# A change to a kernel

A Trainium2 kernel in Tile. Each change is traced through the code before it is run; then its result is given, and at the end why.

## The inputs

From the reference program:

~~~python
kernel_name = 'mk_conv_seq_d2_conv_nhwc96_6575f0'
~~~

The reference program's inputs, by name, type and shape:

~~~text
x: float32 [4, 128, 96, 96]
L0_conv_g_w: float32 [64, 128]
L0_conv_g_b: float32 [64]
L0_conv_theta_w: float32 [64, 128]
L0_conv_theta_b: float32 [64]
L0_conv_phi_w: float32 [64, 128]
L0_conv_phi_b: float32 [64]
L0_conv_W_w: float32 [128, 64]
L0_conv_W_b: float32 [128]
L0_conv_bn_gamma: float32 [128]
L0_conv_bn_beta: float32 [128]
L0_conv_bn_mean: float32 [128]
L0_conv_bn_var: float32 [128]
L1_conv_g_w: float32 [64, 128]
L1_conv_g_b: float32 [64]
L1_conv_theta_w: float32 [64, 128]
L1_conv_theta_b: float32 [64]
L1_conv_phi_w: float32 [64, 128]
L1_conv_phi_b: float32 [64]
L1_conv_W_w: float32 [128, 64]
L1_conv_W_b: float32 [128]
L1_conv_bn_gamma: float32 [128]
L1_conv_bn_beta: float32 [128]
L1_conv_bn_mean: float32 [128]
L1_conv_bn_var: float32 [128]
~~~

## The kernel

This version passes the check below. Parts that the changes do not touch are left out, as marked.

~~~python
from contextlib import ExitStack
import concourse.bass as bass
import concourse.tile as tile
from concourse import mybir
from concourse.bass import ts
from concourse.masks import make_identity
from concourse._compat import with_exitstack
F32 = mybir.dt.float32
I32 = mybir.dt.int32
AF = mybir.ActivationFunctionType
ALU = mybir.AluOpType
AX = mybir.AxisListType
PSUM = bass.MemoryType.PSUM
P = 128
B, C, CI, H, W = 4, 128, 64, 96, 96
HW = H * W
NK = (H // 2) * (W // 2)
QT = 512
NQ = HW // QT
KT = 128
NKT = NK // KT
GT = 6
CC = 4 * W
# ... lines 24 to 28 left out
PT = 2 * QT
NP = HW // PT
KB = 2
NB = NKT // KB
FIRST = 7
NU = 4
UB = 3
UN = 4 * W
UK = UN // 4
TB = NKT // 2
STEPS = (8, 9, 11, 12, 14, 17, 20, 23)
THETAS = 6
ALONE = (1, 10)
LOADS = (4, 12)
# ... lines 43 to 49 stand in the diff
NORM, PROJECT = (1, 11), (3, 13)
PREPARE = (1, 4, 10)
SQ = 32
EXPS = 5
WARM = (5, 3)
CYCLE = 2 * NB
ORDER = ((0, 0), (1, 0), (0, 1), (2, 0), (1, 1), (3, 0), (2, 1), (3, 1))
# ... lines 57 to 62 stand in the diff
    nc = tc.nc
    const = ctx.enter_context(tc.tile_pool(name="const", bufs=1))
    prep = ctx.enter_context(tc.tile_pool(name="prep", bufs=1))
    xp = ctx.enter_context(tc.tile_pool(name="xp", bufs=3))
    kvp = ctx.enter_context(tc.tile_pool(name="kvp", bufs=2))
    work = ctx.enter_context(tc.tile_pool(name="work", bufs=2))
    rowp = ctx.enter_context(
        tc.tile_pool(name="rowp", bufs=2, space=bass.MemoryType.DRAM)
    )
    ps_sc = ctx.enter_context(tc.tile_pool(name="ps_sc", bufs=2, space=PSUM))
    ps_av = ctx.enter_context(tc.tile_pool(name="ps_av", bufs=1, space=PSUM))
    ps_misc = ctx.enter_context(tc.tile_pool(name="ps_misc", bufs=2, space=PSUM))
# ... lines 75 to 77 left out
    ident = const.tile([P, P], F32, name="ident")
    make_identity(nc, ident)
    eps = const.tile([P, 1], F32, name="eps")
    nc.vector.memset(eps, BN_EPS)
    nshift = const.tile([P, 1], F32, name="nshift")
    nc.vector.memset(nshift, -SHIFT)
    ones = const.tile([P, CI], F32, name="ones")
    nc.vector.memset(ones, 1.0)
    extra = len(ORDER) * NP + 1
    notes = const.tile([P, extra + 2, 2], F32, name="notes")
    nc.vector.memset(notes, 0.0)
    square_rows = const.tile([SQ, P], F32, name="square_rows")
    stage = const.tile([P, NK], F32, name="stage")
    pooled = const.tile([P, UB * UK], F32, name="pooled")
    pooled_g = const.tile([P, 2, UB * UK], F32, name="pooled_g")
    sums = [const.tile([P, 2, UN], F32, name=f"sums_{i}") for i in range(2)]
    parts = const.tile([P, SQ], F32, name="parts")
    nc.vector.memset(parts, 1.0)
    limits = const.tile([P, 2], F32, name="limits")
    for i, limit in enumerate((SUM_MAX, 1.0 / SUM_MIN)):
# ... lines 98 to 101 left out
    def slice_of(n):
        used[0] += n
        return spare[:, used[0] - n : used[0]]
    def load_part(b, xt, i, n):
        src = x[b].rearrange("c h w -> c (h w)")
        nc.sync.dma_start(out=xt[:, ts(i, HW // n)], in_=src[:, ts(i, HW // n)])
    def load_x(b, n=6):
        xt = new_x(b)
        for i in range(n):
            load_part(b, xt, i, n)
        return xt
    def as_row(src):
        return src.rearrange("(o c) -> o c", o=1)
    def transposed(src, rows, cols, name, ps=None):
        if ps is None:
            ps = ps_misc.tile([P, QT], F32, tag="misc", name=f"{name}_ps")
        nc.tensor.transpose(ps[:cols, :rows], src, ident[:rows, :rows])
        t = const.tile([cols, rows], F32, name=name)
        nc.vector.tensor_copy(t, ps[:cols, :rows])
        return t
    def turned(dst, src):
        squares = [(i, j) for i in range(src.shape[0] // SQ) for j in range(src.shape[1] // SQ)]
        def step(some):
            for i, j in some:
                nc.vector.transpose(dst[ts(j, SQ), ts(i, SQ)], src[ts(i, SQ), ts(j, SQ)])
        return [lambda n=n: step(squares[n : n + 4]) for n in range(0, len(squares), 4)]
    class Layer:
        def __init__(self, l, p):
            self.l, self.p, self.col = l, p, {}
        def load_gphi(self, engines):
            self.gphi_nat = prep.tile([2 * CI, C], F32, tag="gphi_nat", name=f"gphi_nat_{self.l}")
            for i, key in enumerate(("g", "phi")):
                engines[i].dma_start(out=self.gphi_nat[ts(i, CI), :], in_=self.p[f"{key}_w"])
        def load_theta(self, engine):
            self.theta_nat = prep.tile([CI, C], F32, tag="theta_nat", name=f"theta_nat_{self.l}")
            engine.dma_start(out=self.theta_nat, in_=self.p["theta_w"])
        def load_W(self, engine):
            self.W_nat = slice_of(CI)
            engine.dma_start(out=self.W_nat, in_=self.p["W_w"])
            self.g_b = slice_of(CI)
            engine.dma_start(out=self.g_b, in_=self.p["g_b"].partition_broadcast(C))
        def make_std(self):
            self.std = prep.tile([C, 1], F32, name=f"std_{self.l}")
            nc.scalar.activation(self.std, self.col["bn_var"], AF.Sqrt, bias=eps)
        def make_gphi(self):
# ... lines 147 to 154 stand in the diff
        def steps_gphi(self):
            self.gphi = const.tile([C, 2 * CI], F32, name=f"gphiT_{self.l}")
            return turned(self.gphi, self.gphi_nat)
        def steps_mixed(self):
            low, high = slice(0, CI), slice(CI, P)
            g, phi = slice(0, CI), slice(CI, 2 * CI)
            m = self.mixed = const.tile([P, 7, CI], F32, name=f"mixed_{self.l}")
            w, theta = self.gphi, self.theta
            sub, add = nc.vector.tensor_sub, nc.vector.tensor_add
            def crossed():
                nc.scalar.copy(m[low, 3, :], theta[high])
                nc.scalar.copy(m[high, 1:3, :], w[low].rearrange("p (i c) -> p i c", i=2))
                nc.scalar.copy(m[high, 5, :], theta[low])
            def lower():
# ... lines 169 to 174 left out
            def upper():
                for i in (1, 2):
                    sub(m[high, i, :], m[high, i, :], w[high, phi])
                sub(m[high, 3, :], w[high, g], w[high, phi])
                sub(m[high, 4, :], w[high, g], theta[high])
                sub(m[high, 5, :], m[high, 5, :], theta[high])
            def crossed_again():
                nc.scalar.copy(m[high, 6, :], m[low, 6, :])
                nc.scalar.copy(m[low, 0, :], m[high, 0, :])
            def last():
                add(m[high, 6, :], m[high, 6, :], w[high, phi])
            return [crossed, lower, upper, crossed_again, last]
        def steps_theta(self):
# ... lines 188 to 242 stand in the diff
            self.begin("scale")
            ps = self.pss[0][:, :2]
            for h in range(2):
                nc.tensor.matmul(
                    ps[ts(h, CI), :], lhsT=ones[:CI, :], rhs=self.total[:CI, :],
                    start=True, stop=True,
                )
            nc.vector.reciprocal(self.alpha, ps)
# ... lines 251 to 259 stand in the diff
            def step():
                self.begin(f"half_{k}")
# ... lines 262 to 268 stand in the diff
                    own, other = self.own(l)
                    nc.vector.scalar_tensor_tensor(
                        self.V[other, :], self.pss[l][other, :CI], -0.5, ident[other, other],
                        op0=ALU.mult, op1=ALU.add,
                    )
# ... lines 274 to 279 stand in the diff
                        own, other = self.own(l)
                        Xt, V = self.X[l][other, :], self.V[other, :]
                        rows, lhsT, rhs = ((own, Xt, V), (other, V, Xt))[first]
                        nc.tensor.matmul(
                            self.pss[1 - l][rows, cols], lhsT=lhsT, rhs=rhs, start=True, stop=True
                        )
                for l in range(2):
                    nc.scalar.activation(
                        self.X[l], self.pss[1 - l][:, cols], AF.Identity, scale=2.0 * c
                    )
            return step
        def product(self, name, rhs, take):
            def step():
                self.begin(name)
# ... lines 294 to 321 stand in the diff
                self.square, rest, big, rest, op0=ALU.mult, op1=ALU.mult
            )
            nc.vector.tensor_reduce(self.total[:, :1], self.square, AX.X, ALU.add)
            nc.vector.tensor_scalar(
                notes[:, extra, :1], self.total[:, :1], self.own_alpha,
                SUM_MAX / RESIDUAL / big, ALU.mult, ALU.mult,
# ... lines 328 to 335 stand in the diff
                )
        def steps(self):
            low, todo = NEWTON_LOW, []
            for k in range(NEWTON):
# ... lines 340 to 363 stand in the diff
        nc.vector.memset(rows, 0.0)
        for i, (w, key) in enumerate(wanted):
            n = w.p[key].shape[0]
            engine.dma_start(
                out=rows[i : i + 1, :].rearrange("o (h n) -> o h n", n=n),
                in_=as_row(w.p[key]).unsqueeze(1).to_broadcast([1, C // n, n]),
            )
        def make():
            cols = const.tile([C, SQ], F32, name=f"cols_{name}")
            for step in turned(cols, rows):
                step()
            for i, (w, key) in enumerate(wanted):
                w.col[key] = cols[:, i : i + 1]
        return make
    def two_banks(name):
        return [ps_misc.tile([P, QT], F32, tag="misc", name=f"{name}_{i}") for i in range(2)]
    def crosswise(part, take):
        def half(step):
            for c in range(2):
                for i in range(2):
                    out, lhsT, rhs = part(i, ts(i ^ step, CI), c)
                    nc.tensor.matmul(out, lhsT=lhsT, rhs=rhs, start=step == 0, stop=step == 1)
        return (lambda: half(0)), (lambda: half(1)), take
    class Block:
        def __init__(self, xt, w, store, name):
            self.xt, self.w, self.store, self.name = xt, w, store, name
            self.whole, self.gphi = False, stage
        def begin_keys(self):
# ... lines 392 to 395 left out
            if not self.whole:
                self.thetas = rowp.tile([P, HW // 2], F32, tag="thetas", name=f"thetas_{name}")
        def keys_of(self, k, c, h):
            if self.whole:
# ... lines 400 to 404 left out
        def chunk(self, k, rows):
            first, height, left, width = ((0, 8, 0, 64), (8, 8, 0, 64), (0, 16, 64, 32))[k % 3]
# ... lines 407 to 417 left out
        def products(self, k, ps, upper=True, lower=True):
# ... lines 419 to 421 left out
            cols = slice(0 if upper else QT // 2, QT if lower else QT // 2)
# ... lines 423 to 477 left out
        def square(self, i, k):
# ... lines 479 to 484 left out
    class Unit:
# ... lines 486 to 497 left out
        def pixels(self, j, rows):
            halves = self.blk.xt[rows, :].rearrange("p (c n) -> p c n", c=2)
# ... lines 500 to 528 left out
        def both(self, *some):
            self.pss = two_banks(f"unit_ps_{self.name}")
            self.A, self.B = (ps[:, :UN] for ps in self.pss)
            for c in range(2):
                for bank, (lhsT, rhs) in zip(self.pss, some):
                    nc.tensor.matmul(
                        bank[ts(c, CI), :UN], lhsT=lhsT, rhs=rhs[:, c, :], start=True, stop=True
                    )
# ... lines 537 to 550 left out
        def split_sum(self):
            for i in range(2):
                cols = ts(i, UN // 2)
                nc.scalar.copy(self.s[:, 5, cols], self.pss[i][:, cols])
        def second(self):
# ... lines 556 to 597 left out
        def sixth_sum(self):
            bias = self.blk.w.col["theta_b"]
# ... lines 600 to 612 left out
        def seventh_sum(self):
            bias = self.blk.w.col["theta_b"]
# ... lines 615 to 629 left out
        def pool(self, side, j, i):
            to = pooled if side else pooled_g[:, self.u % 2, :]
            nc.vector.tensor_reduce(
                to[:, ts(j, UK)].rearrange("p (h w) -> p h w", w=W // 2),
                self.s[:, i, :].rearrange("p (h a w b) -> p h w a b", a=2, b=2, w=W // 2),
                AX.XY,
                ALU.max,
            )
        def pools(self):
# ... lines 639 to 642 left out
            ] + (
                [(23, lambda: self.square(0)), (24, lambda: self.square(1))] if self.u % 2 else []
            ) + ([(23, self.centring), (26, self.spread)] if self.u == 0 else [(24, self.spread)])
        def centring(self):
            centre = self.blk.centre
            nc.vector.tensor_reduce(centre[:CI, :], pooled[:CI, :], AX.X, ALU.add)
            nc.vector.tensor_scalar(
                centre[:CI, :], centre[:CI, :], -1.0 / (UB * UK), None, ALU.mult
            )
        def spread(self):
            src = pooled.rearrange("p (b k) -> p b k", k=32)
            planes = self.blk.planes().rearrange("p i (t k) -> p i t k", k=KT)
            if self.u == 0:
                nc.scalar.copy(self.blk.centre[CI:, :], self.blk.centre[:CI, :])
            dst = planes[:, :, :, ts(self.u, 32)]
            nc.scalar.activation(dst[:, 0], src, AF.Identity, bias=self.blk.centre)
            for h in range(2):
                nc.scalar.copy(dst[ts(1 - h, CI), 1], dst[ts(h, CI), 0])
        def mix(self):
            self.pss = two_banks(f"mix_ps_{self.name}")
            for c in range(2):
# ... lines 664 to 670 stand in the diff
            self.mixed_g = stage[:, 2 * UN : 2 * UN + 2 * UB * UK]
            for side in range(2):
                nc.scalar.copy(
                    self.mixed_g[:, ts(side, UB * UK)], self.pss[side][:, : UB * UK]
                )
        def square(self, c):
            src = self.mixed_g[ts(c, CI), :].rearrange("p (b k) -> p b k", k=32)
            for i in range(CI // 32):
                nc.vector.transpose(
                    self.blk.gT[ts(self.u - 1 + c, 32), :, ts(i, 32)], src[ts(i, 32)]
                )
    class Pair:
        def __init__(self, blk, p, number):
            self.blk, self.p, self.number = blk, p, number
            self.name = f"{blk.name}_{p}"
# ... lines 686 to 691 stand in the diff
            return full.rearrange("p (r n) -> p r n", r=2)[:, :, ts(self.p, QT)]
        def theta(self, ps):
            for h in range(2):
                nc.tensor.matmul(
                    ps[ts(h, CI), :], lhsT=self.blk.w.theta,
                    rhs=self.runs(self.blk.xt)[:, h, :], start=True, stop=True,
                )
        def load_theta(self):
            self.th = work.tile([P, QT], F32, tag="theta", name=f"theta_{self.name}", bufs=2)
            nc.sync.dma_start(out=self.th, in_=self.blk.thetas[:, ts(self.p, QT)])
        def theta_alone(self):
            pss = two_banks(f"theta_ps_{self.name}")
            def make():
                for c in range(2):
                    for r in range(2):
                        nc.tensor.matmul(
                            pss[r][ts(c, CI), :], lhsT=self.blk.w.theta[ts(r, CI), :],
                            rhs=self.runs(self.blk.xt)[ts(r, CI), c, :],
# ... lines 710 to 715 left out
        def take_theta(self, ps):
            if self.number == 2:
                self.th = slice_of(QT)
            else:
                self.th = work.tile([P, QT], F32, tag="theta", name=f"theta_{self.name}", bufs=2)
            nc.scalar.activation(self.th, ps, AF.Identity, bias=self.blk.w.col["theta_b"])
        def scores(self, k, rowwise=False):
            ps = ps_sc.tile([P, PT], F32, tag="sc", name=f"sc_{self.name}_{k}")
# ... lines 724 to 739 left out
        def values(self, k):
# ... lines 741 to 750 left out
            if k == NKT - 1 and not self.last:
                self.halves = work.tile([P, PT], F32, tag="halves", name=f"halves_{self.name}")
                nc.scalar.copy(self.halves, self.av)
        def last_denominators(self):
            n = QT // 2
            self.rc = self.sum[:, :QT]
            own, other = self.rc[:, :n], self.rc[:, n:]
# ... lines 758 to 769 left out
            for k in range(n // P):
                cols = ts(k, P)
# ... lines 772 to 779 left out
        def folds(self):
            low, high, n = slice(0, CI), slice(CI, P), QT // 2
            quads = [(i, i ^ 1, i % 2) for i in range(P // SQ)]
            folded = lambda: self.sum[:, :n]
            def cross():
                self.turned = work.tile(
# ... lines 786 to 789 left out
            def add():
                for h in range(2):
                    nc.gpsimd.dma_start(
                        out=self.turned[ts(h, CI)], in_=self.sum[ts(h, CI), ts(h, QT)],
                        accum_op=ALU.add,
# ... lines 795 to 800 left out
            def add_again():
                for i, j, k in quads:
                    nc.gpsimd.dma_start(
                        out=folded()[ts(i, SQ)], in_=self.turned[ts(i, SQ), ts(k, n)],
                        accum_op=ALU.add,
                    )
            def turn():
                turned, m = self.turned[:, :n], n // SQ
# ... lines 809 to 812 left out
                both = work.tile([P, 2, SQ], F32, tag="both", name=f"both_{self.name}", bufs=1)
# ... lines 814 to 831 left out
        def turn(self, h):
            if h == 0:
                self.turned = work.tile(
# ... lines 835 to 837 left out
            nc.vector.tensor_reduce(
                parts[:, ts(h, QT // SQ)],
                self.turned.rearrange("p (b k) -> p b k", k=SQ), AX.X, ALU.add,
            )
        def invert(self):
            four = square_rows.rearrange("p (k q) -> p k q", q=SQ)
            both = work.tile([P, 2, SQ], F32, tag="both", name=f"both_{self.name}", bufs=1)[:SQ]
            for k in range(P // SQ):
                nc.vector.transpose(four[:, k, :], parts[ts(k, SQ), :])
            nc.vector.tensor_reduce(
                both[:, 0, :], four.rearrange("p k q -> p q k"), AX.X, ALU.add
            )
            nc.vector.reciprocal(both[:, 1, :], both[:, 0, :])
            nc.vector.tensor_reduce(notes[:SQ, self.number, :], both, AX.X, ALU.add)
            self.rc = self.halves[:, QT:]
            rows = stage[CI : CI + 4, : QT // 2]
            nc.sync.dma_start(
                out=rows.rearrange("r (b k) -> r b k", k=SQ), in_=both[:, 1, :]
            )
            for i in range(4):
                nc.sync.dma_start(
                    out=self.rc[ts(i // 2, CI), ts(i % 2, QT // 2)],
                    in_=rows[i : i + 1, :].unsqueeze(1).to_broadcast([1, CI, QT // 2]),
                )
        def add_halves(self):
            self.y = self.halves[:, :QT]
            if self.number < late:
                nc.gpsimd.dma_start(out=self.y, in_=self.halves[:, QT:], accum_op=ALU.add)
            else:
                nc.vector.tensor_add(self.y, self.y, self.halves[:, QT:])
        def normalise(self):
            nc.vector.tensor_mul(self.y, self.y, self.rc)
        def multiply(self):
            self.pss = two_banks(f"W_ps_{self.name}")
            n = QT // 2
            if self.folded:
# ... lines 874 to 905 stand in the diff
                        out=here[CI:, :, ts(c, n)],
                        in_=self.y[ts(c, CI), :].rearrange("p (h n) -> p h n", h=2),
                        accum_op=ALU.add,
                    )
            elif self.number < late:
                for h in range(2):
                    nc.scalar.activation(
                        self.halves[:, ts(h, QT)], self.pss[h], AF.Identity,
                        bias=self.blk.w.shift,
                    )
                nc.gpsimd.dma_start(
                    out=here, in_=self.halves.rearrange("p (r n) -> p r n", r=2),
                    accum_op=ALU.add,
                )
            else:
                for h in range(2):
                    dst = here[:, h, :]
                    nc.vector.scalar_tensor_tensor(
                        dst, self.pss[h], self.blk.w.shift, dst, op0=ALU.add, op1=ALU.add
                    )
                self.put()
        def put(self):
            if self.blk.store is not None:
                nc.sync.dma_start(out=self.runs(self.blk.store), in_=self.runs(self.blk.xt))
        def finish(self, check, result):
            n = QT // 2
            good = check()
            y = work.tile([P, PT], F32, tag="halves", name=f"halves_{self.name}")
            for i in range(2):
                rows = [slice(r, r + 1) for r in range(2)] if i == 0 else [slice(0, 2)]
                for r in rows:
                    here = [t.rearrange("p (r n) -> p r n", r=2)[:, r, ts(i, n)] for t in (y, self.av)]
                    rc = self.rc[:, ts(i, n)].unsqueeze(1).to_broadcast([P, r.stop - r.start, n])
                    nc.vector.tensor_mul(*here, rc)
            last = ps_sc.tile([P, PT], F32, tag="sc", name=f"W_ps_{self.name}")
            pss = [[last[:, ts(h, QT)] for h in range(2)], two_banks(f"W_ps_{self.name}")]
            def part(full, i):
                return self.runs(full)[:, :, ts(i, n)]
            nc.tensor.matmul(
                pss[1][1][:, :n], lhsT=ident, rhs=part(self.blk.xt, 1)[:, 1, :],
                start=True, stop=False,
            )
            for i in range(2):
                for r in range(2):
                    for c in range(2):
# ... lines 951 to 957 stand in the diff
            result(good)
            for i in range(2):
                here = part(self.blk.xt, i)
                for h in range(2):
                    dst, ps = here[:, h, :], pss[i][h][:, :n]
                    if i and h:
                        nc.scalar.activation(dst, ps, AF.Identity, bias=self.blk.w.shift)
                    else:
                        nc.vector.scalar_tensor_tensor(
                            dst, ps, self.blk.w.shift, dst, op0=ALU.add, op1=ALU.add
                        )
                nc.sync.dma_start(out=part(self.blk.store, i), in_=here)
    def thetas(both):
        pss = two_banks(f"theta_ps_{both[0].name}")
        def part(i, rows, c):
            pair = both[i]
            return (
                pss[i][ts(c, CI), :], pair.blk.w.theta[rows, :],
                pair.runs(pair.blk.xt[rows, :])[:, c, :],
            )
        def take():
            for i in range(2):
                both[i].take_theta(pss[i])
        return crosswise(part, take)
    ws = [Layer(l, p) for l, p in enumerate(layers)]
    ws[0].load_gphi((nc.scalar, nc.sync))
    xs = {0: load_x(0, 12)}
    ws[0].load_theta(nc.scalar)
    first_cols = columns(
        [(ws[0], "theta_b"), (ws[0], "bn_var"), (ws[1], "bn_var")], "first", nc.scalar,
# ... lines 988 to 990 left out
    rest = ("bn_gamma", "bn_beta", "bn_mean", "W_b")
    other_cols = columns(
        [(w, key) for w in ws for key in rest] + [(ws[1], "theta_b")], "other", nc.sync
# ... lines 994 to 1002 left out
    def begin(n):
        blocks[n].begin_keys()
# ... lines 1005 to 1007 left out
    total = len(pairs) * NB
# ... lines 1009 to 1017 left out
    for step in ws[0].steps_theta():
# ... lines 1019 to 1023 left out
    for j in range(1, FIRST):
# ... lines 1025 to 1037 left out
        for i, k in {2: [(0, 0)], 3: [(0, 1)], 4: [(0, 2)], 5: [(0, 3)], 6: [(1, 0), (1, 1)]}.get(j, []):
            b0.square(i, k)
        if j == 1:
            for w in ws:
# ... lines 1042 to 1044 left out
    after = {8: [other_cols]}
    def then(t, step):
        after[t] = after.get(t, []) + [step]
    fold = Fold()
    made = {}
    def part(w, what, i):
        if i == 0:
            made[w.l, what] = getattr(w, f"steps_{what}")()
        made[w.l, what][i]()
    def parts_of(w, what, times):
        for i, t in enumerate(times):
# ... lines 1056 to 1076 stand in the diff
    def later(t, step):
        tails.setdefault(t, []).append(step)
    for n in range(1, len(blocks)):
        first = (n - 1) * NP * NB // CYCLE * CYCLE
        later(first, lambda n=n: set_x(n))
        later(first + STEPS[3], lambda n=n: begin(n))
        for u in range(NU):
            unit, cycle = Unit(blocks[n], u), first + u * CYCLE
            units[n, u] = unit
            for i, t in enumerate(STEPS):
                assert cycle + t not in stages
                stages[cycle + t] = (unit, i)
            for i, step in unit.build() + unit.pools():
                later(cycle + i, step)
    for n in range(1, len(blocks)):
        for u in (1, 3):
            mixes[(n - 1) * NP * NB // CYCLE * CYCLE + u * CYCLE + MIX] = (n, u)
    loads = {
        6 * CYCLE + 7 + i // 2 * CYCLE + i % 2 * 7: (2, i) for i in range(6)
    } | {
        14 * CYCLE + 14 + (i + 1) // 2 * CYCLE - i % 2 * 7: (3, i) for i in range(6)
    }
    ends = {
        1: (1,), total - 3: (NKT - 8,), total - 2: (NKT - 7,), total - 1: (NKT - 6, NKT - 5),
        total: range(NKT - 4, NKT),
    }
    def is_free(t):
        q, s = 2 * (t // CYCLE), t % CYCLE
        return not (
# ... lines 1106 to 1131 stand in the diff
        even, odd = pairs[q : q + 2] if t < total else (None, None)
        first, second, take = None, *pending
        pending = (None, None)
        if t == 1:
            first = lambda: pairs[0].values(0)
        unit, stage_of = stages.get(t, (None, None))
        assert unit is None or (t not in keys and second is None)
        if t in keys:
            n, i = keys[t]
            first, *pending = blocks[n].chunks(i)
        elif unit:
            first, take = unit.steps[stage_of]
            second = unit.split_rest if stage_of == 0 else None
        elif t in mixes:
            second, take = units[mixes[t]].mix, units[mixes[t]].take_mix
        elif t == THETAS:
            first, *pending = thetas(pairs[1:3])
        elif 0 < q < NP - 1 and s in ALONE:
            second, take = pairs[q + 1 + ALONE.index(s)].theta_alone()
        elif t == total - 1:
            second, take = even.multiply, even.add
        elif gone and s in PROJECT:
# ... lines 1154 to 1162 stand in the diff
                gone = pairs[q - 2 : q]
            if s == 0 and q < late:
                for pair, at in zip((even, odd), FOLDS):
                    for i, step in zip(at, pair.folds()):
                        later(t + i, step)
            for i, at in enumerate(LOADS):
                if s == at and NP - 1 <= q < len(pairs) - 1 - i:
                    pairs[q + 1 + i].load_theta()
            if q == late and s == DRAIN:
                nc.gpsimd.drain()
            if t in loads:
                b, i = loads[t]
# ... lines 1175 to 1177 left out
        for i in range(KB):
            if t < total:
                pairs[now].scores(j * KB + i, rowwise=stage_of == 0 and i == 1)
            if i == 0 and first:
                first()
        if second:
            second()
        for i in range(KB):
            if t < total:
                pairs[now].add_up(j * KB + i)
            if i == (stage_of == 0) and take:
                take()
        if t < 2:
            b0.batch(FIRST - 2 + t)
        if t - 2 in keys and t < NB:
            b0.batch(keys[t - 2][1])
        if t:
            before, j = divmod(t - 1, NB)
            for k in ends.get(t, range(j * KB, (j + 1) * KB)):
                pairs[before].values(k)
        if t < total:
# ... lines 1199 to 1204 stand in the diff
                sooner = q == late and i == 0
                if sooner and s in (SOON, SOON + 1):
                    pair.turn(s - SOON)
                if s == (SOON + 2 if sooner else HALVES[i]):
                    pair.add_halves()
                if sooner and s == SOON + 2:
# ... lines 1211 to 1217 stand in the diff
        for i, k in squares.get(t, []):
            b0.square(i, k)
        for step in tails.pop(t, []):
            step()
        for step in after.pop(t, []):
            step()
    assert not after and not tails
    good = const.tile([P, 2], F32, name="good")
    def check():
        ps = ps_sc.tile([P, PT], F32, tag="sc", name="good_ps")[:1, :1]
        nc.vector.tensor_reduce(good, notes.rearrange("p n w -> p w n"), AX.X, ALU.add)
# ... lines 1229 to 1238 left out
def general_blocks(ctx: ExitStack, tc: tile.TileContext, x: bass.AP, layers, out: bass.AP):
    nc = tc.nc
    const = ctx.enter_context(tc.tile_pool(name="const", bufs=1))
    prep = ctx.enter_context(tc.tile_pool(name="prep", bufs=2))
    xp = ctx.enter_context(tc.tile_pool(name="xp", bufs=2))
    yp = ctx.enter_context(tc.tile_pool(name="yp", bufs=1))
    kvp = ctx.enter_context(tc.tile_pool(name="kvp", bufs=2))
    work = ctx.enter_context(tc.tile_pool(name="work", bufs=3))
# ... lines 1247 to 1249 left out
    ps_misc = ctx.enter_context(tc.tile_pool(name="ps_misc", bufs=1, space=PSUM))
    ident = const.tile([P, P], F32, name="ident")
    make_identity(nc, ident)
    eps = const.tile([P, 1], F32, name="eps")
    nc.vector.memset(eps, BN_EPS)
    def load_x(b):
        xt = xp.tile([C, HW], F32, tag="x", name=f"x_{b}")
        src = x[b].rearrange("c h w -> c (h w)")
# ... lines 1258 to 1268 left out
        ps = ps_misc.tile([P, QT], F32, tag="misc", name=f"{name}_ps")
# ... lines 1270 to 1273 left out
    def load_layer(l, p):
        w = {}
        for name, pair in (("theta", ("theta", "theta")), ("gphi", ("g", "phi"))):
            nat = prep.tile([2 * CI, C], F32, tag="wnat", name=f"{name}_nat_{l}")
            bias = const.tile([2 * CI, 1], F32, name=f"{name}_b_{l}")
# ... lines 1279 to 1289 left out
        nc.scalar.activation(std, var, AF.Sqrt, bias=eps)
        inv = const.tile([C, 1], F32, name=f"inv_{l}")
        nc.vector.reciprocal(inv, std)
        nc.vector.tensor_mul(inv, inv, gamma)
        shift = const.tile([C, 1], F32, name=f"shift_{l}")
        nc.vector.tensor_sub(shift, W_b, mean)
        nc.vector.scalar_tensor_tensor(shift, shift, inv, beta, op0=ALU.mult, op1=ALU.add)
        w["shift"] = shift
        W_nat = prep.tile([C, CI], F32, tag="Wnat", name=f"W_nat_{l}")
        nc.gpsimd.dma_start(out=W_nat, in_=p["W_w"])
        W_bn = prep.tile([C, CI], F32, tag="Wbn", name=f"W_bn_{l}")
# ... lines 1301 to 1344 left out
    def stage1(xt, w, phis, name):
# ... lines 1346 to 1349 left out
            ps = ps_misc.tile([P, QT], F32, tag="misc", name=f"theta_ps_{name}")
            nc.tensor.matmul(ps, lhsT=w["theta"], rhs=xt, start=True, stop=True)
            nc.scalar.activation(th, ps, AF.Identity, bias=w["theta_b"])
        def pair(a, c):
# ... lines 1354 to 1371 left out
            ps = ps_misc.tile([P, QT], F32, tag="misc", name=f"m_ps_{name}")
# ... lines 1373 to 1375 left out
        steps = {0: theta}
# ... lines 1377 to 1381 left out
        steps[n] = negmax
        steps[n + 2] = row
        return th, steps
    def finish(av, xt, w, dst, store, name):
# ... lines 1386 to 1392 left out
            ps = ps_misc.tile([P, QT], F32, tag="misc", name=f"W_ps_{name}")
            nc.tensor.matmul(ps, lhsT=w["W"], rhs=y, start=True, stop=True)
# ... lines 1395 to 1399 left out
        steps = {i: (lambda i=i: recip(i)) for i in range(QT // P)}
# ... lines 1401 to 1428 left out
    def block(xt, w, yt, store, name):
        gphi, phi1, gT = keys_and_values(xt, w, name)
        phis = (phi1, gphi)
        th, first = stage1(xt[:, ts(0, QT)], w, phis, f"{name}_0")
        run(first)
        ending = {}
        for i in range(NQ):
# ... lines 1436 to 1438 left out
            if i + 1 < NQ:
                nxt, steps = stage1(xt[:, ts(i + 1, QT)], w, phis, f"{name}_{i + 1}")
                hooks.append(steps)
            av = stage2(th, phi1, gT, hooks, tag)
            if yt is not None:
                dst, to = yt[:, ts(i, QT)], None
            else:
                dst = work.tile([C, QT], F32, tag="out", name=f"out_{tag}")
# ... lines 1447 to 1450 left out
    xt = load_x(0)
    ws = [load_layer(l, p) for l, p in enumerate(layers)]
    for b in range(B):
# ... lines 1454 to 1457 left out
        xt = nxt
def nonlocal_blocks(tc: tile.TileContext, x: bass.AP, layers, out: bass.AP):
    with tc.tile_pool(name="flag", bufs=1) as pool:
# ... lines 1461 to 1489 left out
~~~

## The check

Each version is built for the chip and then run in the instruction-level simulator with its race detector on. The run must end, and the outputs must be finite and agree with the reference within bounds. A version can fail by a data race, a semaphore race, a deadlock, NaN or inf, wrong values, a read of memory that it has not written, or a refusal by the build. The simulator fills memory that was never written with NaN and refuses most reads of bytes that still belong to an earlier tile. Tile gives a tile its slot at its first write; tiles of one tag take their slots in the order in which the code first writes them, while other ready work may be reordered; a deadlock over slots is found when the kernel is built.

## Change 1, to the kernel above

~~~diff
--- before.py
+++ after.py
@@ -43,7 +43,6 @@
 STORE = 3
 DRAIN = 15
 MIX = 22
-APART = (6, 15)
 FOLDS = (8, 9, 11, 12, 15), (17, 18, 20, 21, 24)
 HALVES = (11, 1)
 SOON = 8
@@ -57,6 +56,7 @@
 SHIFT = 35.0
 SUM_MIN, SUM_MAX = 1e-20, 1e30
 NEWTON, NEWTON_LOW = 14, 2.0**-20
+NEWTONS = (16, 18, 22, 25, 34, 36, 43, 52, 54, 58, 61, 70, 72, 79, 82, 88, 90)
 RESIDUAL, GROWTH = 4e-12, 16384.0
 @with_exitstack
 def shifted_blocks(ctx: ExitStack, tc: tile.TileContext, x: bass.AP, layers, out: bass.AP, flag):
@@ -147,8 +147,7 @@
             self.gphi = transposed(self.gphi_nat, 2 * CI, C, f"gphiT_{self.l}")
         def make_scale(self):
             self.W_bn = slice_of(CI)
-            self.ends = const.tile([C, 2], F32, name=f"ends_{self.l}")
-            self.inv = self.ends[:, 0:1]
+            self.inv = prep.tile([C, 1], F32, name=f"inv_{self.l}")
             nc.vector.reciprocal(self.inv, self.std)
             nc.vector.tensor_mul(self.inv, self.inv, self.col["bn_gamma"])
             nc.vector.tensor_scalar(self.W_bn, self.W_nat, self.inv, None, ALU.mult)
@@ -188,55 +187,53 @@
             self.theta = const.tile([C, CI], F32, name=f"thetaT_{self.l}")
             return turned(self.theta, self.theta_nat)
         def steps_W(self):
-            self.make_scale()
-            return turned_twice(self, self.W_bn) + [self.make_shift]
+            W = self.W = const.tile([2 * CI, C], F32, name=f"WT_{self.l}")
+            both = lambda: nc.scalar.copy(W[CI:, :], W[:CI, :])
+            return [self.make_scale] + turned_later(W[:CI, :], self) + [both, self.make_shift]
         def make_shift(self):
             nc.vector.tensor_mul(self.g_b, self.g_b, self.W_bn)
             through = prep.tile([C, 1], F32, name=f"through_{self.l}")
             nc.vector.tensor_reduce(through, self.g_b, AX.X, ALU.add)
-            shift = self.ends[:, 1:2]
+            shift = const.tile([C, 1], F32, name=f"shift_{self.l}")
             nc.vector.tensor_sub(shift, self.col["W_b"], self.col["bn_mean"])
             nc.vector.scalar_tensor_tensor(
                 shift, shift, self.inv, self.col["bn_beta"], op0=ALU.mult, op1=ALU.add
             )
             nc.vector.tensor_add(shift, shift, through)
             self.shift = shift
-        def split_ends(self):
+        def split_shift(self):
             self.upper, self.lower = (
-                const.tile([C, 2], F32, name=f"ends_{self.l}_{i}") for i in range(2)
+                const.tile([C, 1], F32, name=f"shift_{self.l}_{i}") for i in range(2)
             )
             for i, both in enumerate((self.upper, self.lower)):
                 for h in range(2):
-                    nc.scalar.copy(both[ts(h, CI), :], self.ends[ts(i, CI), :])
-    def turned_twice(layer, src):
-        W = layer.W = const.tile([2 * CI, C], F32, name=f"WT_{layer.l}")
-        return turned(W[:CI, :], src) + [lambda: nc.scalar.copy(W[CI:, :], W[:CI, :])]
+                    nc.scalar.copy(both[ts(h, CI), :], self.shift[ts(i, CI), :])
+    def turned_later(dst, layer):
+        made = []
+        def step(n):
+            if not made:
+                made.extend(turned(dst, layer.W_bn))
+            made[n]()
+        return [lambda n=n: step(n) for n in range(2)]
     class Fold:
         def __init__(self):
-            self.raw = slice_of(P)
             self.X = [slice_of(CI) for _ in range(2)]
             self.V, self.rest, self.square = (slice_of(CI) for _ in range(3))
             self.B = [slice_of(CI) for _ in range(2)]
-            self.M, self.M_bn = slice_of(CI), slice_of(CI)
             self.alpha, self.own_alpha, self.total = slice_of(2), slice_of(1), slice_of(2)
             for l, w in enumerate(ws):
-                w.fold = const.tile([P, 2, CI], F32, name=f"fold_{l}")
+                w.B = const.tile([P, CI], F32, name=f"BT_{l}")
         def own(self, l):
             return ts(l, CI), ts(1 - l, CI)
-        def steps_raw(self):
-            return [step for l, w in enumerate(ws) for step in turned(self.raw[ts(l, CI)], w.W_nat)]
-        def keys_side(self):
-            for l, w in enumerate(ws):
-                for h in range(2):
-                    nc.scalar.copy(w.fold[ts(h, CI), 0, :], self.raw[ts(l, CI), :CI])
-        def squares(self):
-            for l, w in enumerate(ws):
-                A = w.W_nat[:CI, :]
-                nc.vector.tensor_tensor(self.square[:CI, :], A, A, op=ALU.mult)
-                nc.vector.tensor_reduce(
-                    self.total[:CI, l : l + 1], self.square[:CI, :], AX.X, ALU.add
-                )
-                nc.scalar.copy(self.X[l][ts(1 - l, CI), :], A)
+        def left(self, l):
+            return ws[l].W[ts(l, CI), :CI]
+        def right(self, l):
+            return ws[l].W[ts(l, CI), CI:]
+        def squares(self, l):
+            A = ws[l].W_bn[:CI, :]
+            nc.vector.tensor_tensor(self.square[:CI, :], A, A, op=ALU.mult)
+            nc.vector.tensor_reduce(self.total[:CI, l : l + 1], self.square[:CI, :], AX.X, ALU.add)
+            nc.scalar.copy(self.X[l][ts(1 - l, CI), :], A)
         def begin(self, name):
             self.pss = two_banks(f"fold_ps_{name}")
         def scale(self):
@@ -251,9 +248,9 @@
         def init(self):
             for l in range(2):
                 own, other = self.own(l)
-                for rows, src in ((own, self.raw[own, :CI]), (other, self.X[l][other, :])):
-                    nc.vector.tensor_scalar(
-                        self.X[l][rows, :], src, self.alpha[rows, l : l + 1], None, ALU.mult
+                for rows, src in ((own, self.left(l)), (other, self.X[l][other, :])):
+                    nc.scalar.activation(
+                        self.X[l][rows, :], src, AF.Identity, scale=self.alpha[rows, l : l + 1]
                     )
                 nc.scalar.copy(self.own_alpha[own, :], self.alpha[own, l : l + 1])
         def half(self, k):
@@ -262,7 +259,7 @@
                 for l in range(2):
                     own, other = self.own(l)
                     nc.tensor.matmul(
-                        self.pss[l][other, :CI], lhsT=self.raw[own, :CI], rhs=self.X[l][own, :],
+                        self.pss[l][other, :CI], lhsT=self.left(l), rhs=self.X[l][own, :],
                         start=True, stop=True,
                     )
                 for l in range(2):
@@ -274,6 +271,7 @@
             return step
         def whole(self, k, c):
             def step():
+                self.begin(f"whole_{k}")
                 cols = ts(1, CI)
                 for first in range(2):
                     for l in range(2):
@@ -294,28 +292,29 @@
                 for l in range(2):
                     own = ts(l, CI)
                     nc.tensor.matmul(
-                        self.pss[l][:CI, :CI], lhsT=self.X[l][own, :], rhs=rhs()[own, :],
+                        self.pss[l][:CI, :CI], lhsT=self.X[l][own, :], rhs=rhs(l),
                         start=True, stop=True,
                     )
                 for l in range(2):
                     take(l, self.pss[l][:CI, :CI])
             return step
         def residual(self):
+            self.begin("residual")
             cols = ts(1, CI)
             for l, w in enumerate(ws):
                 nc.tensor.matmul(
-                    self.pss[l][ts(l, CI), cols], lhsT=w.W_nat[:CI, :], rhs=self.B[l][:CI, :],
+                    self.pss[l][ts(l, CI), cols], lhsT=w.W_bn[:CI, :], rhs=self.B[l][:CI, :],
                     start=True, stop=True,
                 )
             for l in range(2):
                 own = ts(l, CI)
-                nc.vector.tensor_sub(self.rest[own, :], self.raw[own, CI:], self.pss[l][own, cols])
+                nc.vector.tensor_sub(self.rest[own, :], self.right(l), self.pss[l][own, cols])
         def first(self, l, ps):
-            nc.vector.tensor_copy(self.B[l][:CI, :], ps)
+            nc.scalar.copy(self.B[l][:CI, :], ps)
         def mended(self, l, ps):
             nc.vector.tensor_add(self.B[l][:CI, :], self.B[l][:CI, :], ps)
             for h in range(2):
-                nc.scalar.copy(ws[l].fold[ts(h, CI), 1, :], self.B[l][:CI, :])
+                nc.scalar.copy(ws[l].B[ts(h, CI), :], self.B[l][:CI, :])
         def note(self):
             rest, big = self.rest, 2.0**40
             nc.vector.scalar_tensor_tensor(
@@ -328,8 +327,7 @@
             )
         def note_growth(self):
             for l, w in enumerate(ws):
-                B = w.fold[:, 1, :]
-                nc.vector.tensor_tensor(self.square, B, B, op=ALU.mult)
+                nc.vector.tensor_tensor(self.square, w.B, w.B, op=ALU.mult)
                 nc.vector.tensor_reduce(self.total[:, :1], self.square, AX.X, ALU.add)
                 nc.vector.tensor_scalar(
                     notes[:, extra + l, 1:], self.total[:, :1], 1.0 / SUM_MIN / GROWTH, None, ALU.mult
@@ -340,24 +338,15 @@
                 c = 2.0 / (1.0 + low * (2.0 - low))
                 low *= c * (2.0 - low)
                 todo += [self.half(k), self.whole(k, c)]
-            right = lambda: self.raw[:, CI:]
-            todo += [self.product("first", right, self.first), self.residual]
-            todo += [self.product("mended", lambda: self.rest, self.mended), self.residual]
+            rest = lambda l: self.rest[ts(l, CI), :]
+            todo += [self.product("first", self.right, self.first), self.residual]
+            todo += [self.product("mended", rest, self.mended), self.residual]
             return todo
         def together(self):
             self.begin("together")
             nc.tensor.matmul(
                 self.pss[0][:1, :1], lhsT=ones[:, :1], rhs=ones[:, :1], start=True, stop=True
             )
-        def steps_last(self):
-            w = ws[1]
-            def both():
-                nc.scalar.copy(self.M[:CI, :], ident[:CI, :CI])
-                for step in turned(self.M[CI:, :], self.B[1][:CI, :]):
-                    step()
-            def scaled():
-                nc.vector.tensor_scalar(self.M_bn, self.M, w.inv, None, ALU.mult)
-            return [self.note, self.note_growth, both, scaled] + turned_twice(w, self.M_bn)
     def columns(wanted, name, engine, rows=None):
         if rows is None:
             rows = prep.tile([SQ, C], F32, name=f"rows_{name}")
@@ -664,7 +653,7 @@
                 for side in range(2):
                     nc.tensor.matmul(
                         self.pss[side][ts(c, CI), : UB * UK],
-                        lhsT=self.blk.w.fold[ts(side, CI), 0, :],
+                        lhsT=self.blk.w.W[ts(side, CI), :CI],
                         rhs=pooled_g[ts(side, CI), c, :], start=True, stop=True,
                     )
         def take_mix(self):
@@ -686,6 +675,11 @@
             self.es = {}
             self.last = number == len(ORDER) * NP - 1
             self.folded = not blk.whole and number < late
+        def weights(self, h, c):
+            rows = ts(h, CI)
+            if self.blk.whole:
+                return self.blk.w.W[rows, ts(c, CI)]
+            return self.blk.w.B[rows, :] if c else ident[rows, rows]
         def runs(self, full):
             if self.blk.whole:
                 return full[:, ts(self.p, PT)].rearrange("p (r n) -> p r n", r=2)
@@ -874,32 +868,30 @@
                 for c in range(2):
                     for h in range(2):
                         nc.tensor.matmul(
-                            self.pss[h][ts(c, CI), :n], lhsT=self.blk.w.fold[ts(h, CI), 1, :],
+                            self.pss[h][ts(c, CI), :n], lhsT=self.blk.w.B[ts(h, CI), :],
                             rhs=self.y[ts(h, CI), ts(c, n)], start=True, stop=True,
                         )
                 return
             for c in range(2):
                 for h in range(2):
                     nc.tensor.matmul(
-                        self.pss[h][ts(c, CI), :], lhsT=self.blk.w.W[ts(h, CI), ts(c, CI)],
+                        self.pss[h][ts(c, CI), :], lhsT=self.weights(h, c),
                         rhs=self.y[ts(h, CI), :], start=True, stop=True,
                     )
+        def add_top(self):
+            here, top = self.runs(self.blk.xt), self.halves[:, QT:]
+            nc.scalar.activation(top, self.y, AF.Identity, bias=self.blk.w.upper)
+            for h in range(2):
+                nc.gpsimd.dma_start(
+                    out=here[:CI, h, :], in_=top[ts(h, CI), :], accum_op=ALU.add
+                )
         def add(self):
             here = self.runs(self.blk.xt)
             w, n = self.blk.w, QT // 2
             if self.folded:
-                top = self.halves[:, QT:]
-                nc.scalar.activation(
-                    top, self.y, AF.Identity, bias=w.upper[:, 1:], scale=w.upper[:, :1]
-                )
-                for h in range(2):
-                    nc.gpsimd.dma_start(
-                        out=here[:CI, h, :], in_=top[ts(h, CI), :], accum_op=ALU.add
-                    )
                 for h in range(2):
                     nc.scalar.activation(
-                        self.y[:, ts(h, n)], self.pss[h][:, :n], AF.Identity,
-                        bias=w.lower[:, 1:], scale=w.lower[:, :1],
+                        self.y[:, ts(h, n)], self.pss[h][:, :n], AF.Identity, bias=w.lower
                     )
                 for c in range(2):
                     nc.gpsimd.dma_start(
@@ -951,7 +943,7 @@
                         for h in range(2):
                             nc.tensor.matmul(
                                 pss[i][h][ts(c, CI), :n],
-                                lhsT=self.blk.w.W[ts(h, CI), ts(c, CI)],
+                                lhsT=self.weights(h, c),
                                 rhs=y[ts(h, CI), r * QT + i * n : r * QT + (i + 1) * n],
                                 start=r == 0 and not (i and h), stop=r == 1,
                             )
@@ -1056,21 +1048,17 @@
             then(t, lambda i=i: part(w, what, i))
     for i, step in enumerate(ws[0].steps_mixed()):
         then(3 + i, step)
-    parts_of(ws[0], "W", (11, 12, 13, 17))
+    parts_of(ws[0], "W", (9, 9, 10, 12, 17))
+    parts_of(ws[1], "W", (9, 10, 11, 13, 28))
     then(9, lambda: ws[1].load_gphi((nc.sync, nc.sync)))
     then(9, lambda: ws[1].load_theta(nc.sync))
-    for i, step in enumerate(fold.steps_raw()):
-        then(16 + i, step)
-    then(20, fold.keys_side)
-    then(20, fold.squares)
+    for l in range(2):
+        then(12 + l, lambda l=l: fold.squares(l))
+        then(38 + l, ws[l].split_shift)
     slow = [CYCLE + i // len(PREPARE) * CYCLE + PREPARE[i % len(PREPARE)] for i in range(11)]
     parts_of(ws[1], "gphi", slow[:4])
     parts_of(ws[1], "theta", slow[4:6])
     parts_of(ws[1], "mixed", slow[6:])
-    then(30, ws[1].make_scale)
-    then(32, ws[1].make_shift)
-    for i, w in enumerate(ws):
-        then(38 + i, w.split_ends)
     keys = {3 * j: (0, FIRST + j) for j in range(NB - FIRST)}
     squares = {0: [(1, 2)], 1: [(1, 3)], 5: [(2, k) for k in range(4)]}
     stages, tails, mixes, units = {}, {}, {}, {}
@@ -1106,26 +1094,17 @@
             t in stages or t in mixes or t in keys or t - 1 in keys or t in (THETAS, THETAS + 1)
             or (0 < q < NP - 1 and s in ALONE) or (q and s in PROJECT)
         )
-    firsts, middles, closes = {}, {}, {}
-    todo, t = fold.steps(), CYCLE + 4
-    middles[t], closes[t] = fold.scale, fold.init
-    while todo:
-        t += 1
-        if is_free(t):
-            middles[t] = todo.pop(0)
-            if t % CYCLE in APART:
-                t += 1
-                assert is_free(t)
-                firsts[t] = todo.pop(0)
-            else:
-                closes[t] = todo.pop(0)
-    assert t < (NP + 2) * NB + 4
+    firsts, closes = {15: fold.scale}, {15: fold.init}
+    todo = [None] + fold.steps()
+    for t in NEWTONS:
+        assert is_free(t) and t not in firsts
+        firsts[t], closes[t] = todo.pop(0), todo.pop(0) if todo else None
+    assert not todo and t < (NP + 2) * NB + 3
     while not is_free(t + 1):
         t += 1
     firsts[t + 1] = fold.together
-    for i, step in enumerate(fold.steps_last()):
-        then(t + 2 + i, step)
-    assert t + i + 3 < min(loads)
+    then(t + 2, fold.note)
+    then(t + 3, fold.note_growth)
     gone, pending = [], (None, None)
     for t in range(total + 1):
         q, s = 2 * (t // CYCLE), t % CYCLE
@@ -1154,9 +1133,9 @@
             pair = gone[PROJECT.index(s)]
             second, take = pair.multiply, pair.add
             later(t + STORE, pair.put)
-        if t in firsts or t in middles:
+        if t in firsts:
             assert first is None and second is None
-            first, second = firsts.get(t), middles.get(t)
+            first = firsts[t]
         if t < total:
             now, j = divmod(t, NB)
             if s == 0 and q:
@@ -1199,6 +1178,8 @@
             for i, pair in enumerate(gone):
                 if s == NORM[i]:
                     pair.normalise()
+                if s == NORM[i] + 1 and pair.folded:
+                    pair.add_top()
             for i, pair in enumerate((even, gone[1] if gone else None)):
                 if pair is None:
                     continue
@@ -1211,7 +1192,7 @@
                     pair.invert()
             if q == late and s == 15:
                 even.normalise()
-        if t in closes:
+        if closes.get(t):
             closes[t]()
         if t == total - 1:
             odd.last_denominators()
~~~

### Trace

1. Hunks in order.
 - Constants: `APART` goes, `NEWTONS` (17 times) comes.
 - `make_scale`: `inv` becomes its own `prep` tile.
 - `steps_W`: five steps for both layers, `WT_l` made from `W_bn`.
 - `make_shift`, `split_shift`: `[C, 1]` shift tiles replace `ends`.
 - `Fold`: `raw`, `M`, `M_bn` and `fold_l` go; `BT_l`, `left`, `right`, `squares(l)` come.
 - `init`, `half`, `whole`, `product`, `residual`: new sources, and extra `begin` calls on tag `misc`.
 - `first`, `mended`, `note_growth`: `B` in place of `fold`.
 - `steps_last` removed; `mix` reads `w.W`; `weights` added.
 - `multiply`, `add`, `finish` changed; `add_top` split off.
 - Step times, the Newton schedule, the `firsts`/`closes` handling, and the `add_top` call.

2. Schedule count. NK = 2304, NKT = 18, NB = 9, CYCLE = 18, NP = 9. `steps()` gives 14·2 + 4 = 32 items, and `[None]` makes 33. Seventeen times pop 17 firsts and 16 closes, which is 33, so the last close is None and `assert not todo` holds. t=16 takes None and half_0; t=18 takes whole_0 and half_1. Index 29 (product first) is a close, 30 a residual as a first, 31 (mended) is the close at 88, and 32 is the residual at 90.

3. Does every time satisfy `is_free`? Block 1 stages are 8, 9, 11, 12, 14, 17, 20, 23 plus 18u; block 2 starts at 72 with 80, 81, 83, 84, 86, 89, 92, 95. Mixes are at 40, 76, 112 and later; keys are 0 and 3. The Newton phases s are 16, 0, 4, 7, 16, 0, 7, 16, 0, 4, 7, 16, 0, 7, 10, 16, 0. None hits PROJECT (3, 13). s=10 is t=82 with q=8, where `0 < q < NP - 1` is false. 90 < 102 holds. t=91 has q=10, s=1 and is free, so `together` goes there. The slot at 15 is also clear of the stages 14 and 17. All asserts close.

4. `steps_W` dependencies. `turned` on a [128, 64] source gives 8 squares, so two steps, which matches `range(2)`; five steps meet five times in each tuple. Layer 0: scale 9, turns 9 and 10, `both` 12, shift 17. Layer 1: scale 9, turns 10 and 11, `both` 13, shift 28. `other_cols` runs at 8, before the gamma read at 9. `make_std` and `load_W` are called on lines left out; printed code does not show whether layer 1's load precedes t=9, and no claim rests on it.

5. Could `inv_0` and `inv_1` contend for one slot of `prep` (bufs=1), since `inv_0` lives to 17? `const`, also bufs=1, holds two named but untagged tiles from one statement that live together (`sums_{i}`, and the old `fold_{l}`). Different names evidently take different slots, so there is no cycle. Space falls: two 512-byte `fold` tiles become two of 256 bytes, the spare slices lose 256 columns, and `inv` adds two tiny tiles.

6. First reads in `Fold`. `squares(0)` at 12 and `squares(1)` at 13 write both columns of `total[:CI]` and the other half of each X; `scale` at 15 reads both. `init` closes 15. `left(1)` is `W[64:128, :64]`, written by `both` at 13. Its activation has output, input and scale all on rows `own`, then all on `other`: SBUF operands with a per-partition scale, which ScalarE takes. `nc.scalar.copy` from PSUM in `first` is legal too.

7. `whole` now opens fresh banks. Does it read bytes nobody wrote? For l=0 it writes columns 64..127 of `pss[1]` on rows own and other; for l=1 of `pss[0]`. Both banks are full over the 128 rows which the activation reads. V was already evacuated from half's banks. `residual` writes rows `ts(l, CI)` and reads just those. Each matmul has `start=True`, so stale written-bits do not matter.

8. Slots of `misc` (bufs=2). A first finishes its reads within its own body, then the close opens two more. Old code also placed fold steps in arbitrary free times between unit stages, including phases 0, 4, 7 and 16. Times 15 and 16 are new for cycle 0; several unit bodies are left out, but `take` evacuates in the same t where shown. `residual` reuses the name `fold_ps_residual_i`; `ident` and `eps` are already named twice across the two functions, and the tag is explicit. No printed rule makes this fatal.

9. Algebra. `W` holds W_bn transposed. Newton inverts the scaled top A, and `rest = right - A^T B`, so bottom = B^T top. `mix` applies `W[rows, :CI]`, hence y is already the scaled top product. `add_top` adds y plus the upper shift; `add` adds B^T y plus the lower shift. Late non-whole pairs use `ident[rows, rows]` for c=0 and `B` for c=1 with the full shift, in `finish` too. Block 0 keeps the full W. This agrees throughout.
   Could row scaling spoil convergence? `note` and `note_growth` still feed `notes`, from which `check` forms the flag that `result` takes; `general_blocks` stands beside it, though the branch is left out. Gammas are not shown.

10. Times of use. The first folded pair is number 9, as `gone[1]` at q=10: normalise 101, `add_top` 102, multiply 103. `upper` exists from 38/39 and `B` from 88. `mix` at 40 reads W, ready at 12. `note` at 92 follows the residual at 90. `growth` at 93 reads finished B.

11. `add_top` moved ahead of `multiply`. It overwrites `halves[:, QT:]` after `add_halves` (s=11, or s=1) and after `normalise` in code order. It only reads y; the later write of y in `add` is a tracked write-after-read. The Trainium skill warns that an accumulating DMA loses writes to the same bytes in between; here top uses rows below 64 and bottom rows from 64, h picks disjoint runs, and tracking orders `put` at t+3 behind them. A late `rc` read of that half is excluded because only `normalise` uses `rc` in printed code.

12. Weighing: no fault found. The riskiest new access is `left(1)` read at t=15, closed by `both` at 13 from `(9, 10, 11, 13, 28)`. Residual doubt sits in the unseen load times and in conditioning. The forecast is a pass.

Verdict before the run: it passes the check (chance of passing: 84 in 100).

### Result

The version passed the check.

## Why change 1 passed

A near version deadlocked:

~~~text
DeadlockException: Deadlock detected!
Tile unit_ps_1_0_0_0_916 (needed by I-918, InstMatmult from kernel.py::521) is waiting for a slot of tag 'misc' of pool 'ps_misc' (bufs=2); all of that tag's slots are held by fold_ps_half_0_0_901, fold_ps_half_0_1_902.
If the tiles on a line above must be live at the same time, raise bufs= for their tag or give some of them another tag.
  line 1464, in kernel: with _tile.TileContext(nc) as tc:
~~~

From that version to this one:

~~~diff
--- before.py
+++ after.py
@@ -272,4 +272,5 @@
         def whole(self, k, c):
             def step():
+                self.begin(f"whole_{k}")
                 cols = ts(1, CI)
                 for first in range(2):
@@ -299,4 +300,5 @@
             return step
         def residual(self):
+            self.begin("residual")
             cols = ts(1, CI)
             for l, w in enumerate(ws):
~~~

The easiest place to break is the gap between `half(k)` and `whole(k, c)`. `todo = [None] + fold.steps()` makes `half_0` a close at t=16 and `whole_0` a first at t=18. `STEPS` puts a stage of the first unit at t=17, and that stage may take both slots of tag `misc` (bufs=2).

The line that keeps this right is `self.begin(f"whole_{k}")`. `half` is then the last user of its banks: its `scalar_tensor_tensor` moves them into `V`, and they can be released before the unit's matmuls.

In the near version `whole_0` still writes and reads `self.pss`, the `half_0` banks, after the unit in code order. The message shows this: `unit_ps_1_0_0_0_916` waits while `fold_ps_half_0_0_901` and `fold_ps_half_0_1_902` hold both slots. The t=17 stage is the likely requester.

`self.begin("residual")` guards the same gap: product `first` closes t=82, its residual comes at 88, with unit stages at 83, 84 and 86. `mended` closes 88 and its residual is at 90, with a stage at 89. No run shows that gap failing alone.

The kernel before the change put both steps in the same t or in t and t+1, so nothing came between. The rule, that one tag's first writes follow code order and its slots are limited, comes from the check's text and the message.

On a chip. No chip run of this version is shown, and a pass in the simulator leaves that open.

The trace in hindsight. The forecast was right. Steps 2, 3, 7 and 8 hold the facts that decide it, and their times recount correctly, but none joins them. Step 7 tests the fresh banks of `whole` only for unwritten bytes. Step 8 tests the slots in general terms and ends on the reused tile name ("No printed rule makes this fatal"), without asking whether the banks of `half_0` would live across t=17.

Step 11 is false in "only `normalise` uses `rc` in printed code": `finish` also multiplies by `self.rc[:, ts(i, n)]`, and `invert` fills it. Those uses are on pairs that are not folded, so `add_top` is unharmed.

Steps 4 and 9 leave layer 1's load time and the conditioning open on lines left out. The pass settles the load time for the simulated inputs, and also the `prep` slots that step 5 inferred. It does not settle the conditioning, because the branch between the flag and `general_blocks` is left out and a pass does not show which path gave the outputs.

Step 1 is also inexact on `first`: it wrote `self.B` before the change too, and only its copy moved from `nc.vector.tensor_copy` to `nc.scalar.copy`. Nothing in the verdict rests on it.

To carry over. When a schedule change separates two steps that share PSUM tiles, list which other users of that tag now fall between them in code order. With all slots held, if the tiles' last use waits for work queued behind that user's first write on the same engine, move that last use before the write, let the later step open its own tiles, or, as the message says, raise `bufs=` or use another tag.
